# A change to a kernel

A Trainium2 kernel in raw Bass. Each change is traced through the code before it is run; then its result is given, and at the end why.

## The inputs

From the reference program:

~~~python
kernel_name = 'mk_gnn_resnorm_d1_gnn_r16_466f2a'
~~~

The reference program's inputs, by name, type and shape:

~~~text
x: float32 [3125, 128]
src: int32 [100000]
dst: int32 [100000]
edge_type_5: int32 [100000]
L0_gnn_W_Q: float32 [5, 8, 128, 16]
L0_gnn_W_K: float32 [5, 8, 128, 16]
L0_gnn_W_V: float32 [5, 8, 128, 16]
L0_gnn_attn_bias: float32 [5, 8]
L0_gnn_out_proj_w: float32 [128, 128]
L0_gnn_out_proj_b: float32 [128]
L0_gnn_ln_gamma: float32 [128]
L0_gnn_ln_beta: float32 [128]
~~~

## The kernel

This version passes the check below. Parts that the changes do not touch are left out, as marked.

~~~python
import concourse.bass as bass
from concourse import mybir
from contextlib import ExitStack
from dataclasses import dataclass, field
N = 3125
E = 100000
R = 5
H = 8
D = 16
C = 128
NB = 25
NQ = 196
# ... lines 13 to 26 left out
KR = 15
OR = 4
# ... lines 29 to 31 left out
G = 3
STREAM = 66
NW = STREAM
LASTW = NW - 1
QW512 = 512
GH = G * R * H
# ... lines 38 to 49 left out
def turn_of(m):
    if m < 192:
        return m // G, m % G
    if m < NQ:
        return 64 + (m - 192) // 2, (m - 192) % 2
    return STREAM, m - NQ
# ... lines 56 to 58 left out
def home(m):
    if m in (1, 2):
        return KR + m - 1
    if m >= NQ:
        return KR + m - NQ
    return m % KR
# ... lines 65 to 118 left out
PIECES = ((0, 2), (2, 6), (6, 13), (13, NB))
# ... lines 120 to 123 left out
def reach(i, kind):
    lo, hi = {"forward": (0, 512), "backward": (-64, 512), "shift": (-64, 448),
              "total": (-128, 448), "weigh": (-128, 384)}[kind]
    if i == 0:
        lo = 0
    if i == LASTW:
        hi = 576
    return lo, hi
RING = 2048
# ... lines 133 to 140 left out
def total_runs(i):
    return runs(i, *reach(i, "total"), 64, RING, 512)[::-1]
def norm_runs(i):
    return runs(i, *reach(i, "weigh"), 64, RING)
def weigh_runs(i):
    return runs(i, *reach(i, "weigh"), 0, RING)
FORWARD = counts([(i, len(forward_runs(i))) for i in range(NW)])
BACKWARD = counts([(i, len(backward_runs(i))) for i in range(NW)])
SHIFT = counts([(i, len(shift_runs(i))) for i in range(NW)])
SUM = counts([(i, len(sum_runs(i))) for i in range(NW)])
TOTAL = counts([(i, len(total_runs(i))) for i in range(NW)])
NORM = counts([(i, len(norm_runs(i))) for i in range(NW)])
WEIGH = counts([(i, len(weigh_runs(i))) for i in range(NW)])
@dataclass
class Plan:
    turn: dict = field(default_factory=dict)
    shift: dict = field(default_factory=dict)
    total: dict = field(default_factory=dict)
    back: dict = field(default_factory=dict)
    fronts: dict = field(default_factory=dict)
    done: dict = field(default_factory=dict)
# ... lines 162 to 172 stand in the diff
        s = G * i + G if i < 64 else 192 + 2 * (i - 63)
        p.turn[s], p.shift[s + 1], p.total[s + 2] = i, i, i
        if i >= 1:
            p.back[s + 3 if i < LASTW - 1 else s + 2] = [i - 1] if i < LASTW else [i - 1, i, i + 1]
    at = {}
    for f in range(NQ + 2):
        i, g = turn_of(f)
        at[f] = G * i + 10 + g if i < 62 else 196 + (f - 185) // 2
        p.fronts.setdefault(at[f], []).append(f)
    ready = {}
    for d in range(NB):
        last = max(f for f in range(NQ + 2) if low_block(quad_of(f)) <= d <= last_block(quad_of(f)))
        ready[d] = at[last] + 2
    p.order = sorted(range(NB), key=lambda d: (ready[d], d))
    for o, d in enumerate(p.order):
        p.done.setdefault(ready[d], []).append(o)
    o = 0
    for n in SIZES:
        p.groups.append(range(o, o + n))
        o += n
    free = 0
# ... lines 194 to 209 stand in the diff
    with ctx:
        def sb(name, shape, dt=F32):
            return ctx.enter_context(nc.sbuf_tensor(name, shape, dt))
        def ps(name, shape, dt=F32):
            return ctx.enter_context(nc.psum_tensor(name, shape, dt))
        def sem(name):
            return ctx.enter_context(nc.semaphore(name))
        def sems(name, n):
            return [sem(f"{name}{k}") for k in range(n)]
# ... lines 219 to 221 left out
        MX = nc.dram_tensor("MXtab", [ROWS, H], F32).ap()
# ... lines 223 to 227 left out
        wq = sb("wq", [128, R, C])
        xs = sb("xs", [128, NB, C])
        aggT = sb("aggT", [128, NB * 128 + 32])
        hb = sb("hb", [128, 10, C])
# ... lines 232 to 234 left out
        pen = sb("pen", [128, NW + 1, 4, G, R], BF16)
        woT = sb("woT", [128, C])
        small = sb("small", [128, R * H + 3 * C])
        bb = small[:, 0:R * H].rearrange("p (r h) -> p r h", h=H)
        bob, gab, beb = (small[:, R * H + k * C:R * H + (k + 1) * C] for k in range(3))
        ident = sb("ident", [128, 128])
# ... lines 241 to 245 left out
        n0m = sb("n0m", [1, NQ + 2], I32)
        kbm = sb("kbm", [1, NQ + 2], I32)
        flag = sb("flag", [1, 1], I32)
        pp = [ps(f"pp{i}", [128, 512]) for i in range(4)]
        LT = ps("LT", [128, 1024])
# ... lines 251 to 317 left out
        kv = ring[:, :].rearrange("p (s j c) -> p s j c", s=KR + 2, j=4)
# ... lines 319 to 322 left out
        av = room.take([2, 4 * C])
        stc = room.take([R, 3, C], BF16)
        Fb = room.take([RING], parts=GH)
        Xb = room.take([RING], parts=GH)
        Sb = room.take([RING], parts=GH)
        Wb = room.take([RING], parts=GH)
        assert room.off <= POOL
        Mt = sb("Mt", [GH, 640])
        Et = sb("Et", [GH, 640])
        Tt = sb("Tt", [GH, 704])
        Yt = sb("Yt", [GH, 704])
# ... lines 334 to 337 left out
        ohn = sb("ohn", [128, 2, 4, 32])
        LW = sb("LW", [128, 3, 4, G, H])
        LX = sb("LX", [128, 4, G, H])
        LM = sb("LM", [128, 2, 4 * G, R, H])
        npid = sb("npid", [128, 1])
        one = sb("one", [128, 1])
        epst = sb("epst", [128, 1])
        tiny = sb("tiny", [128, 1])
        st = sb("st", [128, 2, 6])
        mv = sb("mv", [128, 2, 10, 2])
        sd = sb("sd", [128, 2, 10])
        vset, counted, pset = sem("vset"), sem("counted"), sem("pset")
        nat_in, typ_in, first_in, edges_in = sem("nat_in"), sem("typ_in"), sem("first_in"), sem("edges_in")
        xT_in, xb_in, clamp_in = sems("xT_in", len(PIECES)), sem("xb_in"), sem("clamp_in")
        kvw_in, qw_in, small_in = sem("kvw_in"), sem("qw_in"), sem("small_in")
        k_lift, v_lift, r4_lift = sem("k_lift"), sem("v_lift"), sem("r4_lift")
        k_packed, v_packed, r4_packed = sem("k_packed"), sem("v_packed"), sem("r4_packed")
        q_lift, q4_lift = sem("q_lift"), sem("q4_lift")
        kv_stored, qf_stored = sems("kv_stored", 2), sems("qf_stored", len(FIRST_Q))
        rk_stored, mt_stored = sem("rk_stored"), sem("mt_stored")
        tick = sem("tick")
        g_fill, g_tri, tab_filled = sem("g_fill"), sem("g_tri"), sem("tab_filled")
        q_packed, q4_packed, qt_stored = sem("q_packed"), sem("q4_packed"), sem("qt_stored")
        qg_lift, qg4_lift = sem("qg_lift"), sem("qg4_lift")
        ga_vec, ga_mm, ga_in, mx_put = sem("ga_vec"), sem("ga_mm"), sem("ga_in"), sem("mx_put")
        gb_vec, gb_mm, gb_in, gb_exp, acc_put = sem("gb_vec"), sem("gb_mm"), sem("gb_in"), sem("gb_exp"), sem("acc_put")
        gc_in, gc_vec, gc_turn = sem("gc_in"), sem("gc_vec"), sem("gc_turn")
        gf_mm, gf_vec, gf_root, gf_out = sem("gf_mm"), sem("gf_vec"), sem("gf_root"), sem("gf_out")
        fast_set = sem("fast_set")
        kv_in = sems("kv_in", 6)
        rk_in, keys_dist, onehot = sems("rk_in", 3), sem("keys_dist"), sem("onehot")
        qwin_in, tq_stored, xq_in = sems("qwin_in", 3), sems("tq_stored", 2), sems("xq_in", 2)
        qsum, qcut = sem("qsum"), sem("qcut")
        q_expanded, q_times_k, logit = sem("q_expanded"), sem("q_times_k"), sem("logit")
        mask_in, spread_out, kept, turned = sems("mask_in", 2), sem("spread_out"), sem("kept"), sem("turned")
        run_max, full_max, below, exped = sem("run_max"), sem("full_max"), sem("below"), sem("exped")
        run_sum, full_sum, logged, normed, weight = (
            sem("run_sum"), sem("full_sum"), sem("logged"), sem("normed"), sem("weight"))
# ... lines 376 to 382 stand in the diff
        plan = schedule()
        def group(o):
            return [g for g, members in enumerate(plan.groups) if o in members][0]
        def quads_until(i):
            return len([m for m in range(NQ) if turn_of(m)[0] <= i])
        def fronts_until(s):
            return sum(len(v) for k, v in plan.fronts.items() if k <= s)
        def parts(ap):
            return ap.rearrange("p (r c) -> p r c", c=C)
        def lift(e, b, to, w, r0, r1):
            return e.matmul(to, xT[:, b * 128:(b + 1) * 128],
# ... lines 394 to 399 left out
        def window(e, regs, table, k, scale, last):
            base = k - k % 8
            n = min(8, last - base)
            if k % 8 == 0:
                e.load(regs[:n], table[0:1, base:base + n])
            return e.snap(regs[k % 8], min_val=0, max_val=(N - 1) * scale)
        def at_ring(buf, i, lo, hi, shift):
            p = (512 * i + lo + shift) % RING
            return buf[:, p:p + hi - lo]
        def turned_at(i, lo, hi):
            p = (512 * i + lo) % 1024
            return LT[0:GH, p:p + hi - lo]
        def mask_at(i, kind, lo, hi, shift):
            if lo >= 512:
# ... lines 414 to 421 stand in the diff
            e.dma_start(natt.rearrange("p c e -> p (c e)"), natural[:, 2 * (MROW + 1):]).then_inc(typ_in, 16)
            e.dma_start(first[:, :], firsts.partition_broadcast(128)).then_inc(first_in, 16)
            e.dma_start(est.rearrange("p k t -> p (k t)"), edges).then_inc(edges_in, 16)
            for g in range(G):
                e.dma_start(clamp[g * R * H:(g + 1) * R * H, :],
                            params[0:R * H].rearrange("(p c) -> p c", c=1)).then_inc(clamp_in, 16)
            for b in range(NB):
# ... lines 429 to 431 left out
                e.dma_start(KV[b * 640:(b + 1) * 640, :].rearrange("(p r) c -> p (r c)", r=R),
# ... lines 433 to 445 left out
            e.dma_start(xs.rearrange("p b c -> p (b c)"), x_b).then_inc(xb_in, 16)
        def sync_general(e):
            e.wait_ge(g_fill, 2)
            e.dma_start(MX.rearrange("(p r) c -> p r c", p=128),
                        fillm[:, None, :].broadcast_to([128, ROWS // 128, H])).then_inc(tab_filled, 16)
# ... lines 451 to 551 left out
        def scalar_setup(e):
# ... lines 553 to 558 left out
            for b in range(NB):
# ... lines 560 to 564 left out
                e.activation(stg[:, b % 2, 0:4, C:2 * C], parts(pp[2 + b % 2][:, :]), ACT.Copy).then_inc(v_packed, 1)
                e.wait_ge(r4_lift, b + 1)
                e.activation(stg[:, b % 2, 4, :], pp[4 + b % 2][:, 0:2 * C], ACT.Copy).then_inc(r4_packed, 1)
        def scalar_general(e):
            for b in range(NB):
# ... lines 570 to 572 left out
                e.activation(stq[:, b % 2, 0:4, 0:C], parts(pp[b % 2][:, :]), ACT.Copy).then_inc(q_packed, 1)
            with e.Fori(0, NT) as i:
                e.wait_ge(gb_vec, i * 8 + 6)
                e.activation(EV[:, C:AW], ex[:, :], ACT.Exp).then_inc(gb_exp, 1)
            for b in range(NB):
                for k in range(2):
                    e.wait_ge(gf_vec, 1 + 13 * b + (4 if k == 0 else 11))
                    e.activation(fsd[:, b % 2:b % 2 + 1], fmv[:, b % 2, 1:2], ACT.Sqrt,
                                 bias=feps[:, 0:1]).then_inc(gf_root, 1)
        def scalar_fast(e):
            def keys(m):
                e.wait_ge(rk_in[m % 3], 16 * (m // 3 + 1))
                if m >= 1:
                    e.wait_ge(onehot, m)
                else:
                    e.wait_ge(fast_set, 1)
                    e.wait_ge(kv_stored[0], 16 * 13)
                    e.wait_ge(kv_stored[1], 16 * 12)
                e.activation(ab[:, :], rkb[:, m % 3, :], ACT.Abs, bias=npid[:, 0:1]).then_inc(keys_dist, 1)
                e.wait_ge(keys_dist, m + 1)
                if m >= OR:
# ... lines 594 to 604 stand in the diff
                    r0, r1 = (0, 4) if half == 0 else (4, R)
                    e.wait_ge(qsum, 6 * n + turn + 1)
# ... lines 607 to 641 stand in the diff
                scalar_general(e)
            with e.Else():
                scalar_fast(e)
        def vector_setup(e):
            e.wait_ge(nat_in, 16)
            e.tensor_copy(fd[:, :, :], natd[:, :, :]).then_inc(vset, 1)
# ... lines 648 to 651 left out
            e.tensor_scalar(mask[:, :, 0, 0:641], differ[:, :, 0:641], LOW, None, ALU.mult).then_inc(vset, 1)
            e.tensor_tensor(reld[:, :, :], fd[:, :, 129:641], fd[:, :, 129:130].broadcast_to([HQ, 2, 512]),
# ... lines 654 to 656 left out
            e.scalar_tensor_tensor(reld[:, :, :], reld[:, :, :], 5.0, natt[:, :, :], ALU.mult, ALU.add).then_inc(vset, 1)
            e.tensor_scalar(pad[:, :, :], fd[:, :, 129:641], float(N), -1000.0, ALU.is_ge, ALU.mult).then_inc(vset, 1)
            e.wait_ge(vset, VSET["pad"])
            e.tensor_tensor(relk.rearrange("p c (j n) -> p c n j", j=4), pad.rearrange("p c (n j) -> p c n j", j=4),
                            reld.rearrange("p c (n j) -> p c n j", j=4), ALU.add).then_inc(vset, 1)
            e.wait_ge(qw_in, 16)
            e.tensor_scalar(wq[:, :, :], wq[:, :, :], 0.25, None, ALU.mult).then_inc(vset, 1)
            e.wait_ge(pset, PSET["id"])
            e.tensor_scalar(negb[:, :], ident[:, :], -1.0, None, ALU.mult).then_inc(vset, 1)
# ... lines 666 to 729 left out
        def vector_general(e):
# ... lines 731 to 822 left out
            for b in range(NB):
# ... lines 824 to 830 left out
                for k in range(2):
# ... lines 832 to 837 left out
                    e.reciprocal(fsd[:, b % 2:b % 2 + 1], fsd[:, b % 2:b % 2 + 1]).then_inc(gf_vec, 1)
                    e.wait_ge(gf_vec, v + 3)
                    e.tensor_scalar(h if k == 0 else res[:, b, :], h, fmv[:, b % 2, 0:1], fsd[:, b % 2:b % 2 + 1],
                                    ALU.subtract, ALU.mult).then_inc(gf_vec, 1)
                    if k == 0:
                        e.wait_ge(gf_vec, v + 4)
                        e.tensor_tensor(h, h, gab[:, :], ALU.mult).then_inc(gf_vec, 1)
                        e.wait_ge(gf_vec, v + 5)
                        e.tensor_tensor(h, h, beb[:, :], ALU.add).then_inc(gf_vec, 1)
                        e.wait_ge(gf_vec, v + 6)
                        e.tensor_tensor(h, h, xs[:, b, :], ALU.add).then_inc(gf_vec, 1)
        def vector_fast(e):
            n0 = [e.alloc_register(f"n0{m}") for m in range(8)]
            e.wait_ge(pset, PSET["pid"])
            e.tensor_scalar(npid[:, :], pid[:, :], -1.0, None, ALU.mult).then_inc(fast_set, 1)
            e.memset(one[:, :], 1.0).then_inc(fast_set, 1)
            e.memset(epst[:, :], EPS).then_inc(fast_set, 1)
            e.memset(tiny[:, :], 1e-12).then_inc(fast_set, 1)
            e.memset(LW[:, :, :, :, :], 0.0).then_inc(fast_set, 1)
            e.memset(LX[:, :, :, :], 0.0).then_inc(fast_set, 1)
            e.wait_ge(clamp_in, G * 16)
            e.tensor_scalar(clamp[:, :], clamp[:, :], -1.0, NEG, ALU.mult, ALU.add).then_inc(fast_set, 1)
            e.memset(aggT[:, :], 0.0).then_inc(fast_set, 1)
            e.wait_ge(fast_set, 8)
            e.wait_ge(small_in, 2 * 16)
            for n in range(len(FIRST_Q)):
                e.wait_ge(qf_stored[n], 16)
            for s in range(plan.steps):
# ... lines 866 to 871 stand in the diff
                    e.wait_ge(full_max, BACKWARD[i])
                    if i >= 2:
                        e.wait_ge(normed, NORM[i - 2])
                    for a, b in shift_runs(i):
                        e.scalar_tensor_tensor(at_ring(Xb, i, a, b, 64), Mt[:, a - base:b - base], clamp[:, 0:1],
                                               turned_at(i, a, b), ALU.max, ALU.subtract).then_inc(below, 1)
                if s in plan.total:
                    i = plan.total[s]
                    base, end = reach(i, "total")
                    e.wait_ge(run_sum, SUM[i])
                    if i >= 1:
                        e.wait_ge(normed, NORM[i - 1])
                    for k, (a, b) in enumerate(total_runs(i)):
                        if k:
                            e.wait_ge(full_sum, (TOTAL[i - 1] if i else 0) + k)
                        e.tensor_tensor_scan(
                            Tt[:, a - base:b - base][:, ::-1], mask_at(i, 1, a, b, 1)[:, ::-1],
                            at_ring(Sb, i, a, b, 64)[:, ::-1], 0.0 if k == 0 else Tt[:, b - base:b - base + 1],
                            ALU.mult, ALU.max).then_inc(full_sum, 1)
                if s < NQ:
                    e.wait_ge(q_expanded, s + 1)
                    e.wait_ge(kv_in[s % 6], 64 * (s // 6 + 1))
                    if s >= 1:
                        e.wait_ge(logit, s)
                    e.tensor_tensor(
                        prod[:, :].rearrange("p (j c) -> p j c", j=4),
# ... lines 898 to 914 stand in the diff
                    q = quad_of(f)
                    e.tensor_tensor(
                        ohn[:, f % 2, :, :], reln[:, 4 * q:4 * q + 4, None].broadcast_to([128, 4, 32]),
                        io32[:, None, :].broadcast_to([128, 4, 32]), ALU.is_equal).then_inc(nodes, 1)
                if s < NQ:
                    i, g = turn_of(s)
                    e.wait_ge(q_times_k, s + 1)
                    if i >= 3:
                        e.wait_ge(spread_out, i - 2)
                    if i == 3:
                        e.wait_ge(kept, 1)
                    e.tensor_reduce(LW[:, i % 3, :, g, :], prod[:, :].rearrange("p (j h d) -> p j h d", j=4, d=D),
                                    AX.X, ALU.add).then_inc(logit, 1)
                if o is not None:
# ... lines 929 to 943 stand in the diff
                    e.wait_ge(mask_in[i % 2], 48 * (i // 2 + 1))
                    if i == LASTW:
                        e.wait_ge(mask_in[(i + 1) % 2], 48 * ((i + 1) // 2 + 1))
                    if i >= 3:
                        e.wait_ge(full_max, BACKWARD[i - 3])
                    for k, (a, b) in enumerate(forward_runs(i)):
                        if i or k:
                            e.wait_ge(run_max, (FORWARD[i - 1] if i else 0) + k)
                        e.tensor_tensor_scan(
                            at_ring(Fb, i, a, b, 0), mask_at(i, 0, a, b, 0), turned_at(i, a, b),
                            at_ring(Fb, i, a - 1, a, 0) if i or k else LOW, ALU.add, ALU.max).then_inc(run_max, 1)
                if s in plan.turn:
                    i = plan.turn[s]
                    base, end = reach(i, "backward")
                    e.wait_ge(run_max, FORWARD[i])
                    if i >= 1:
                        e.wait_ge(below, SHIFT[i - 1])
                    for k, (a, b) in enumerate(backward_runs(i)):
                        if k:
                            e.wait_ge(full_max, (BACKWARD[i - 1] if i else 0) + k)
                        e.tensor_tensor_scan(
                            Mt[:, a - base:b - base][:, ::-1], mask_at(i, 0, a, b, 1)[:, ::-1],
# ... lines 966 to 997 stand in the diff
                    e.bn_stats(st[:, 0, :], hb[:, d % 10, :]).then_inc(mean1, 1)
                    e.wait_ge(mean1, 2 * d + 1)
                    e.bn_aggr(mv[:, 0, d % 10, :], st[:, 0, :]).then_inc(mean1, 1)
                if s in plan.shift:
                    i = plan.shift[s]
                    base = reach(i, "shift")[0]
                    e.wait_ge(exped, i + 1)
                    if i >= 3:
                        e.wait_ge(full_sum, TOTAL[i - 3])
                    for k, (a, b) in enumerate(sum_runs(i)):
                        if i or k:
                            e.wait_ge(run_sum, (SUM[i - 1] if i else 0) + k)
# ... lines 1010 to 1045 stand in the diff
            vector_setup(e)
            with e.If(way(e)):
                vector_general(e)
            with e.Else():
                vector_fast(e)
        def gpsimd_setup(e):
            e.memset(ident[:, :], 0.0).then_inc(pset, 1)
            e.wait_ge(pset, PSET["id0"])
            e.affine_select(out=ident[:, :], in_=ident[:, :], compare_op=ALU.not_equal, fill=1.0, base=0,
                            pattern=[[-1, 128]], channel_multiplier=1).then_inc(pset, 1)
            e.iota(pid[:, :], [[0, 1]], base=0, channel_multiplier=1,
                   allow_small_or_imprecise_dtypes=True).then_inc(pset, 1)
            e.iota(io32[:, :], [[1, 32]], base=0, channel_multiplier=0,
                   allow_small_or_imprecise_dtypes=True).then_inc(pset, 1)
            e.memset(ones[:, :], 1.0).then_inc(pset, 1)
            for k in range(2):
                for lo, hi, value in LIMITS[k]:
                    e.memset(lims[0:1, k, lo:hi], float(value)).then_inc(pset, 1)
        def gpsimd_general(e):
# ... lines 1065 to 1072 left out
            with e.Fori(0, NT) as i:
# ... lines 1074 to 1080 left out
                e.indirect_dma_start(MX, bass.IndirectOffsetOnAxis(wi[:, 0:1], 0), gmx[:, :], None).then_inc(mx_put, 16)
            with e.Fori(0, NT) as i:
                e.wait_ge(gb_vec, i * 8 + 4)
                e.sem_inc(tick, 1)
                e.indirect_dma_start(gkv[:, :], None, KV, bass.IndirectOffsetOnAxis(gvi[:, 0:1], 0)).then_inc(gb_in, 16)
                e.indirect_dma_start(gm[:, :], None, MX, bass.IndirectOffsetOnAxis(gki[:, 0:1], 0)).then_inc(gb_in, 16)
                e.indirect_dma_start(ga[:, :], None, ACC, bass.IndirectOffsetOnAxis(gki[:, 0:1], 0)).then_inc(gb_in, 16)
                e.wait_ge(gb_vec, i * 8 + 8)
                e.sem_inc(tick, 1)
                e.indirect_dma_start(ACC, bass.IndirectOffsetOnAxis(wi[:, 0:1], 0), up[:, :], None).then_inc(acc_put, 16)
        def gpsimd_fast(e):
            for m in range(NQ):
# ... lines 1093 to 1095 left out
                if m >= KR:
                    e.wait_ge(weighed, m - KR + 1)
# ... lines 1098 to 1101 left out
                for j in range(4):
                    e.indirect_dma_start(
                        kv[:, home(m), j, :], None, KV,
                        bass.IndirectOffsetOnAxis(kvi[:, 4 * q + j:4 * q + j + 1], 0)).then_inc(kv_in[m % 6], 16)
        def gpsimd(e):
            gpsimd_setup(e)
            with e.If(way(e)):
# ... lines 1109 to 1117 stand in the diff
            e.wait_ge(kvw_in, 16)
            for b in range(NB):
                for k, (lo, _) in enumerate(PIECES):
                    if b == lo:
                        e.wait_ge(xT_in[k], 16)
                if b >= 2:
                    e.wait_ge(k_packed, b - 1)
                lift(e, b, pp[b % 2][:, :], W[:, 0, :, :], 0, 4).then_inc(k_lift, 1)
                if b >= 2:
                    e.wait_ge(v_packed, b - 1)
                lift(e, b, pp[2 + b % 2][:, :], W[:, 1, :, :], 0, 4).then_inc(v_lift, 1)
                if b >= 2:
                    e.wait_ge(r4_packed, b - 1)
                lift(e, b, pp[4 + b % 2][:, 0:C], W[:, 0, :, :], 4, 5)
                lift(e, b, pp[4 + b % 2][:, C:2 * C], W[:, 1, :, :], 4, 5).then_inc(r4_lift, 1)
                if b == COUNT:
                    e.wait_ge(vset, VSET["v3r"])
                    e.wait_ge(pset, PSET["ones"])
                    e.matmul(pp[7][0:1, 256:260], ones[0:HQ, :], viol[:, :], start=True, stop=True).then_inc(counted, 1)
                for n, at in enumerate(EARLY):
                    q = FIRST_Q[n]
                    if b == at[0]:
# ... lines 1140 to 1143 left out
                        lift(e, q, pp[6][:, :], wq, 0, 4).then_inc(q_lift, 1)
# ... lines 1145 to 1147 left out
        def tensor_general(e):
# ... lines 1149 to 1161 left out
            with e.Fori(0, NT) as i:
# ... lines 1163 to 1165 left out
                for h in range(H):
                    last = e.matmul((LB0, LB1)[h // 4][:, (h % 4) * 128:(h % 4 + 1) * 128],
                                    lg[:, h:h + 1].broadcast_to([128, 128]), ident[:, :], start=True, stop=True)
                last.then_inc(ga_mm, 1)
            with e.Fori(0, NT) as i:
                e.wait_ge(gb_vec, i * 8 + 1)
                e.matmul(KR_, gkc[:, 0:1].broadcast_to([128, 128]), ident[:, :], start=True, stop=True).then_inc(gb_mm, 1)
                e.wait_ge(gb_vec, i * 8 + 7)
                e.matmul(TT, eq[:, :], EV[:, :], start=True, stop=True).then_inc(gb_mm, 1)
            for b in range(NB):
                e.wait_ge(gc_vec, 9 * b + 8)
                e.transpose(pp[4][:, 0:128], cg[:, :], ident[:, :]).then_inc(gc_turn, 1)
            e.wait_ge(gc_vec, 9 * NB)
            e.wait_ge(small_in, 2 * 16)
            for b in range(NB):
                e.wait_ge(gf_vec, 1 + (13 * (b - 1) + 1 if b else 0))
                e.matmul(pp[6][:, 0:128], aggT[:, b * 128:(b + 1) * 128], woT[:, :], start=True,
                         stop=True).then_inc(gf_mm, 1)
        def tensor_fast(e):
            def queries(m):
# ... lines 1186 to 1189 left out
                for j in range(4):
                    for k in range(3):
                        last = e.matmul(pp[2 + m % 2][:, j * C:(j + 1) * C], ohr[:, m % OR, j * C:(j + 1) * C],
                                        qwin[:, m % 2, k * C:(k + 1) * C], start=(k == 0), stop=(k == 2))
                last.then_inc(q_expanded, 1)
            def turn(i, n):
                to = LT[0:GH, 512 * (i % 2):512 * (i % 2) + 4 * n].rearrange("p (n j) -> p n j", j=4)
                e.wait_ge(spread_out, i + 1)
# ... lines 1198 to 1217 stand in the diff
                for j in range(4):
                    last = e.matmul(to[0:m, :, j, :],
# ... lines 1220 to 1234 stand in the diff
                P = pp[1][:, 0:(r1 - r0) * C]
                if n or turn:
                    e.wait_ge(qcut, 6 * n + turn)
                if part == 0:
                    e.wait_ge(xq_in[n % 2], 16 * (n // 2 + 1))
                    e.matmul(P, xqT[:, n % 2, :], wq[:, r0:r1, :].rearrange("p r c -> p (r c)"), start=True,
# ... lines 1241 to 1248 left out
            e.wait_ge(fast_set, 8)
            queries(0)
            for s in range(plan.steps):
                if s + 1 < NQ:
                    queries(s + 1)
                if s in plan.turn:
                    i = plan.turn[s]
# ... lines 1256 to 1276 stand in the diff
            tensor_setup(e)
            with e.If(way(e)):
                tensor_general(e)
            with e.Else():
                tensor_fast(e)
# ... lines 1282 to 1300 left out
def kernel(**inputs):
# ... lines 1302 to 1325 left out
    args = [nc.dram_tensor(n, a.shape, mybir.dt.from_np(a.dtype), kind="ExternalInput").ap() for n, a in arrays.items()]
    args.append(nc.dram_tensor("out_0", (N, C), F32, kind="ExternalOutput").ap())
# ... lines 1328 to 1330 left out
~~~

## The check

Each version is built for the chip and then run in the instruction-level simulator with its race detector on. The run must end, and the outputs must be finite and agree with the reference within bounds. A version can fail by a data race, a semaphore race, a deadlock, NaN or inf, wrong values, a read of memory that it has not written, or a refusal by the build. The simulator fills memory that was never written with NaN and refuses most reads of bytes that still belong to an earlier tile. The race detector takes semaphore waits and drains, with what follows from them, as order. Queue order serves between TensorE's matmuls and transposes, except in the row-tile case below; on another engine it does not order a compute instruction's write after an earlier compute instruction's read, whatever the distance. It also counts as data races, when nothing orders them, two engines on one PSUM bank and 32-partition quadrant, reads included; two matmuls from different row tiles of one tiling mode into one bank and quadrant; and two Pool instructions in which different Q7 cores both read or both write the same 16 partitions, the cores being counted from each operand's start partition. A wait on an engine's compute instruction covers its earlier compute instructions. Most reads of SBUF or PSUM bytes last written under another tensor's name are refused, padding included.

## Change 1, to the kernel above

~~~diff
--- before.py
+++ after.py
@@ -162,11 +162,10 @@
     order: list = field(default_factory=list)
     groups: list = field(default_factory=list)
     root: dict = field(default_factory=dict)
-    inverse: dict = field(default_factory=dict)
     norm1: dict = field(default_factory=dict)
     norm2: dict = field(default_factory=dict)
     steps: int = 0
-SIZES = (5, 5, 5, 4, 1, 5)
+SIZES = (5, 5, 5, 4, 1, 1, 1, 1, 1, 1)
 def schedule():
     p = Plan()
     for i in range(NW):
@@ -194,16 +193,14 @@
     for g, members in enumerate(p.groups):
         n = len(members)
         s = max(ready[p.order[members[-1]]] + 1, free)
-        p.root[s] = (g, 1)
-        p.inverse[s + 1] = (g, 1)
+        p.root.setdefault(s, []).append((g, 1))
         for k in range(n):
-            p.norm1[s + 2 + k] = members[k]
-        k = s + 2 + n
-        p.root[k] = (g, 2)
-        p.inverse[k + 1] = (g, 2)
-        p.norm2[k + 1] = list(members)
-        free = k + 2
+            p.norm1[s + 1 + k] = members[k]
+        p.root.setdefault(s + n, []).append((g, 2))
+        p.norm2[s + n + 1] = list(members)
+        free = s + n
     p.steps = max(*p.fronts, *p.norm2) + 3
+    assert all(len(v) <= 3 for v in p.done.values()) and all(len(v) <= 2 for v in p.fronts.values())
     return p
 def build(nc, x_t, x_b, w_kv, w_q, w_o, params, edges, natural, firsts, out):
     ctx = ExitStack()
@@ -376,7 +373,7 @@
         attn, nodes, weighed, collected, added = (
             sem("attn"), sem("nodes"), sem("weighed"), sem("collected"), sem("added"))
         projected, resid, mean1 = sem("projected"), sem("resid"), sem("mean1")
-        root_done, inverse_done = sem("root_done"), sem("inverse_done")
+        root_log, root_done = sem("root_log"), sem("root_done")
         n1_done, g1_done, g2_done, stat2, mean2, n2_done = (
             sem("n1_done"), sem("g1_done"), sem("g2_done"), sem("stat2"), sem("mean2"), sem("n2_done"))
         out_put = sems("out_put", 10)
@@ -414,8 +411,11 @@
                 i, lo, hi = i + 1, lo - 512, hi - 512
             return mk[:, i % 2, kind, 128 + shift + lo:128 + shift + hi]
         def bank_of(n):
-            return pp[{63: 2, 64: 3, 66: 1}.get(n, 7)]
-        sums = (pp[0], pp[6])
+            return pp[{64: 2, 65: 3, 66: 1}.get(n, 6 + n % 2)]
+        def sums_at(k):
+            return pp[0][:, 32 * k:32 * (k + 1)]
+        def project_at(k):
+            return pp[0][:, 128 * (k + 1):128 * (k + 2)]
         def sync_setup(e):
             e.dma_start(W.rearrange("p k r c -> p (k r c)"), w_kv).then_inc(kvw_in, 16)
             e.dma_start(natd.rearrange("p c e -> p (c e)"), natural[:, 0:2 * (MROW + 1)]).then_inc(nat_in, 16)
@@ -594,11 +594,7 @@
                     e.wait_ge(q_expanded, m - OR + 1)
                 e.wait_ge(fast_set, 2)
                 e.activation(ohr[:, m % OR, :], ab[:, :], ACT.Relu, bias=one[:, 0:1], scale=-1.0).then_inc(onehot, 1)
-            keys(0)
-            keys(1)
-            for s in range(plan.steps):
-                if s + 2 < NQ:
-                    keys(s + 2)
+            def take_q(s):
                 n, turn = divmod(s, QSTEPS)
                 if turn < 6 and n < len(LATER_Q):
                     half, part = divmod(turn, 3)
@@ -607,35 +603,51 @@
                     if n >= 1:
                         e.wait_ge(tq_stored[(n - 1) % 2], 16 * ((n - 1) // 2 + 1))
                     e.activation(stc[:, r0:r1, part, :], parts(pp[1][:, 0:(r1 - r0) * C]), ACT.Copy).then_inc(qcut, 1)
+            def exp_shift(i):
+                lo, hi = reach(i, "shift")
+                e.wait_ge(below, SHIFT[i])
+                if i >= 1:
+                    e.wait_ge(run_sum, SUM[i - 1])
+                e.activation(Et[:, 0:hi - lo], at_ring(Xb, i, lo, hi, 64), ACT.Exp, scale=-1.0).then_inc(exped, 1)
+            def log_total(i):
+                lo, hi = reach(i, "weigh")
+                e.wait_ge(full_sum, TOTAL[i])
+                e.wait_ge(fast_set, 4)
+                e.activation(Tt[:, 0:hi - lo], Tt[:, 0:hi - lo], ACT.Ln, bias=tiny[0:GH, 0:1]).then_inc(logged, 1)
+            def exp_weigh(i):
+                lo, hi = reach(i, "weigh")
+                e.wait_ge(normed, NORM[i])
+                for a, b in weigh_runs(i):
+                    if i >= 4:
+                        e.wait_ge(attn, i - 3)
+                    e.activation(at_ring(Wb, i, a, b, 0), Yt[:, a - lo:b - lo], ACT.Exp, scale=-1.0).then_inc(weight, 1)
+            def root(g, k):
+                lo, hi = plan.groups[g][0], plan.groups[g][-1] + 1
+                y = sd[:, k - 1, lo % 10:(hi - 1) % 10 + 1]
+                if k == 1:
+                    e.wait_ge(mean1, 2 * hi)
+                else:
+                    e.wait_ge(mean2, hi)
+                e.wait_ge(fast_set, 3)
+                e.activation(y, mv[:, k - 1, lo % 10:(hi - 1) % 10 + 1, 1], ACT.Ln, bias=epst[:, 0:1]).then_inc(root_log, 1)
+                e.wait_ge(root_log, 2 * g + k)
+                e.activation(y, y, ACT.Exp, scale=-0.5).then_inc(root_done, 1)
+            e.preload_act_table_set("natural_log_exp_and_others")
+            keys(0)
+            keys(1)
+            for s in range(plan.steps):
+                if s >= 1:
+                    take_q(s - 1)
                 if s in plan.shift:
-                    i = plan.shift[s]
-                    lo, hi = reach(i, "shift")
-                    e.wait_ge(below, SHIFT[i])
-                    if i >= 1:
-                        e.wait_ge(run_sum, SUM[i - 1])
-                    e.activation(Et[:, 0:hi - lo], at_ring(Xb, i, lo, hi, 64), ACT.Exp, scale=-1.0).then_inc(exped, 1)
+                    exp_shift(plan.shift[s])
                 if s in plan.total:
-                    i = plan.total[s]
-                    lo, hi = reach(i, "weigh")
-                    e.wait_ge(full_sum, TOTAL[i])
-                    e.wait_ge(fast_set, 4)
-                    e.activation(Tt[:, 0:hi - lo], Tt[:, 0:hi - lo], ACT.Ln, bias=tiny[0:GH, 0:1]).then_inc(logged, 1)
-                    e.wait_ge(normed, NORM[i])
-                    for a, b in weigh_runs(i):
-                        if i >= 4:
-                            e.wait_ge(attn, i - 3)
-                        e.activation(at_ring(Wb, i, a, b, 0), Yt[:, a - lo:b - lo], ACT.Exp,
-                                     scale=-1.0).then_inc(weight, 1)
-                if s in plan.root:
-                    g, k = plan.root[s]
-                    lo, hi = plan.groups[g][0], plan.groups[g][-1] + 1
-                    if k == 1:
-                        e.wait_ge(mean1, 2 * hi)
-                    else:
-                        e.wait_ge(mean2, hi)
-                    e.wait_ge(fast_set, 3)
-                    e.activation(sd[:, k - 1, lo % 10:(hi - 1) % 10 + 1], mv[:, k - 1, lo % 10:(hi - 1) % 10 + 1, 1],
-                                 ACT.Sqrt, bias=epst[:, 0:1]).then_inc(root_done, 1)
+                    log_total(plan.total[s])
+                if s + 2 < NQ:
+                    keys(s + 2)
+                if s in plan.total:
+                    exp_weigh(plan.total[s])
+                for g, k in plan.root.get(s, []):
+                    root(g, k)
         def scalar(e):
             scalar_setup(e)
             with e.If(way(e)):
@@ -866,6 +878,22 @@
                 o = plan.norm1.get(s)
                 if o is not None:
                     y = hb[:, o % 10, :]
+                if s - 2 in plan.fronts or s - 1 in plan.done:
+                    if projects_until(s - 1):
+                        e.wait_ge(projected, projects_until(s - 1))
+                    e.wait_ge(collected, fronts_until(s - 2))
+                for k, f in enumerate(plan.fronts.get(s - 2, [])):
+                    lo, hi = (1, 32) if f in (1, 2) else (0, 1) if f >= NQ else (0, 32)
+                    to = aggT[:, bass.ds(window(e, n0, n0m, f, 1, NQ + 2), 32)][:, lo:hi]
+                    if f:
+                        e.wait_ge(added, f)
+                    e.tensor_tensor(to, to, sums_at(k)[:, lo:hi], ALU.add).then_inc(added, 1)
+                for k, d in enumerate(plan.done.get(s - 1, [])):
+                    e.wait_ge(xb_in, 16)
+                    if d >= 10:
+                        e.wait_ge(n2_done, d - 9)
+                        e.wait_ge(out_put[d % 10], 16 * (d // 10))
+                    e.tensor_tensor(hb[:, d % 10, :], project_at(k), xs[:, plan.order[d], :], ALU.add).then_inc(resid, 1)
                 if s in plan.shift:
                     i = plan.shift[s]
                     base = reach(i, "backward")[0]
@@ -898,17 +926,9 @@
                         pp[2 + s % 2][:, :].rearrange("p (j c) -> p j c", j=4),
                         kv[:, home(s), :, 0:C], ALU.mult).then_inc(q_times_k, 1)
                 if o is not None:
-                    e.wait_ge(inverse_done, 2 * group(o) + 1)
+                    e.wait_ge(root_done, 2 * group(o) + 1)
                     e.scalar_tensor_tensor(y, y, mv[:, 0, o % 10, 0:1], gab[:, :], ALU.subtract,
                                            ALU.mult).then_inc(n1_done, 1)
-                for d in plan.done.get(s, []):
-                    k = plan.done[s].index(d)
-                    e.wait_ge(projected, d + 1)
-                    e.wait_ge(xb_in, 16)
-                    if d >= 10:
-                        e.wait_ge(n2_done, d - 9)
-                        e.wait_ge(out_put[d % 10], 16 * (d // 10))
-                    e.tensor_tensor(hb[:, d % 10, :], project_at(s, k), xs[:, plan.order[d], :], ALU.add).then_inc(resid, 1)
                 for f in plan.fronts.get(s, []):
                     if f >= 2:
                         e.wait_ge(collected, f - 1)
@@ -929,15 +949,40 @@
                     e.wait_ge(n1_done, o + 1)
                     e.scalar_tensor_tensor(y, y, sd[:, 0, o % 10:o % 10 + 1], xs[:, plan.order[o], :], ALU.mult,
                                            ALU.add).then_inc(g1_done, 1)
-                if s in plan.total:
-                    i = plan.total[s]
-                    base = reach(i, "weigh")[0]
-                    e.wait_ge(logged, i + 1)
-                    if i >= 1:
-                        e.wait_ge(weight, WEIGH[i - 1])
-                    for a, b in norm_runs(i):
-                        e.tensor_tensor(Yt[:, a - base:b - base], at_ring(Xb, i, a, b, 64), Tt[:, a - base:b - base],
-                                        ALU.add).then_inc(normed, 1)
+                if s + 1 in plan.turn:
+                    i = plan.turn[s + 1]
+                    last = quads_until(i)
+                    e.wait_ge(logit, last)
+                    if i >= 2:
+                        e.wait_ge(turned, i - 1)
+                    e.tensor_tensor(
+                        LM[:, i % 2, :, :, :],
+                        LW[:, i % 3, :, :, :].rearrange("p j g h -> p (j g) h")[:, :, None, :].broadcast_to([128, 12, R, H]),
+                        pen[:, i, :, :, :].rearrange("p j g r -> p (j g) r")[:, :, :, None].broadcast_to([128, 12, R, H]),
+                        ALU.add).then_inc(spread_out, 1)
+                    if i == 0:
+                        e.tensor_copy(LX[:, :, 0:2, :], LW[:, 0, :, 1:3, :]).then_inc(kept, 1)
+                    if i == LASTW:
+                        e.wait_ge(kept, 1)
+                        e.wait_ge(turned, i)
+                        e.tensor_tensor(
+                            LM[:, (i + 1) % 2, :, :, :],
+                            LX.rearrange("p j g h -> p (j g) h")[:, :, None, :].broadcast_to([128, 12, R, H]),
+                            pen[:, NW, :, :, :].rearrange("p j g r -> p (j g) r")[:, :, :, None].broadcast_to([128, 12, R, H]),
+                            ALU.add).then_inc(spread_out, 1)
+                for f in plan.fronts.get(s, []):
+                    i, g = turn_of(f)
+                    e.wait_ge(attn, i + 1)
+                    if f >= 2:
+                        e.wait_ge(collected, f - 1)
+                    e.tensor_tensor(
+                        av[:, f % 2, :].rearrange("p (j h d) -> p j h d", j=4, d=D),
+                        kv[:, home(f), :, C:2 * C].rearrange("p j (h d) -> p j h d", d=D),
+                        bank_of(i)[:, 32 * g:32 * g + 32].rearrange("p (j h) -> p j h", j=4)[:, :, :, None].broadcast_to(
+                            [128, 4, H, D]), ALU.mult).then_inc(weighed, 1)
+                if o is not None:
+                    e.wait_ge(g1_done, o + 1)
+                    e.tensor_tensor(y, y, beb[:, :], ALU.add).then_inc(g2_done, 1)
                 if s in plan.turn:
                     i = plan.turn[s]
                     e.wait_ge(turned, i + 1 if i < LASTW else i + 2)
@@ -966,32 +1011,18 @@
                             at_ring(Fb, i, a, b, 0)[:, ::-1], LOW if k == 0 else Mt[:, b - base:b - base + 1],
                             ALU.add, ALU.max).then_inc(full_max, 1)
                 if o is not None:
-                    e.wait_ge(g1_done, o + 1)
-                    e.tensor_tensor(y, y, beb[:, :], ALU.add).then_inc(g2_done, 1)
-                for f in plan.fronts.get(s, []):
-                    i, g = turn_of(f)
-                    e.wait_ge(attn, i + 1)
-                    if f >= 2:
-                        e.wait_ge(collected, f - 1)
-                    e.tensor_tensor(
-                        av[:, f % 2, :].rearrange("p (j h d) -> p j h d", j=4, d=D),
-                        kv[:, home(f), :, C:2 * C].rearrange("p j (h d) -> p j h d", d=D),
-                        bank_of(i)[:, 32 * g:32 * g + 32].rearrange("p (j h) -> p j h", j=4)[:, :, :, None].broadcast_to(
-                            [128, 4, H, D]), ALU.mult).then_inc(weighed, 1)
-                if o is not None:
                     e.wait_ge(g2_done, o + 1)
                     e.bn_stats(st[:, 1, :], y).then_inc(stat2, 1)
-                for f in plan.fronts.get(s - 1, []):
-                    lo, hi = (1, 32) if f in (1, 2) else (0, 1) if f >= NQ else (0, 32)
-                    to = aggT[:, bass.ds(window(e, n0, n0m, f, 1, NQ + 2), 32)][:, lo:hi]
-                    e.wait_ge(collected, f + 1)
-                    if f:
-                        e.wait_ge(added, f)
-                    e.tensor_tensor(to, to, sums[f % 2][:, lo:hi], ALU.add).then_inc(added, 1)
-                if o is not None:
-                    e.wait_ge(stat2, o + 1)
-                    e.bn_aggr(mv[:, 1, o % 10, :], st[:, 1, :]).then_inc(mean2, 1)
-                for d in plan.done.get(s, []):
+                if s in plan.total:
+                    i = plan.total[s]
+                    base = reach(i, "weigh")[0]
+                    e.wait_ge(logged, i + 1)
+                    if i >= 1:
+                        e.wait_ge(weight, WEIGH[i - 1])
+                    for a, b in norm_runs(i):
+                        e.tensor_tensor(Yt[:, a - base:b - base], at_ring(Xb, i, a, b, 64), Tt[:, a - base:b - base],
+                                        ALU.add).then_inc(normed, 1)
+                for d in plan.done.get(s - 1, []):
                     e.wait_ge(resid, d + 1)
                     if d:
                         e.wait_ge(mean1, 2 * d)
@@ -1010,36 +1041,12 @@
                         e.tensor_tensor_scan(
                             at_ring(Sb, i, a, b, 64), mask_at(i, 1, a, b, 0), Et[:, a - base:b - base],
                             at_ring(Sb, i, a - 1, a, 64) if i or k else 0.0, ALU.mult, ALU.add).then_inc(run_sum, 1)
-                if s + 1 in plan.turn:
-                    i = plan.turn[s + 1]
-                    last = quads_until(i)
-                    e.wait_ge(logit, last)
-                    if i >= 2:
-                        e.wait_ge(turned, i - 1)
-                    e.tensor_tensor(
-                        LM[:, i % 2, :, :, :],
-                        LW[:, i % 3, :, :, :].rearrange("p j g h -> p (j g) h")[:, :, None, :].broadcast_to([128, 12, R, H]),
-                        pen[:, i, :, :, :].rearrange("p j g r -> p (j g) r")[:, :, :, None].broadcast_to([128, 12, R, H]),
-                        ALU.add).then_inc(spread_out, 1)
-                    if i == 0:
-                        e.tensor_copy(LX[:, :, 0:2, :], LW[:, 0, :, 1:3, :]).then_inc(kept, 1)
-                    if i == LASTW:
-                        e.wait_ge(kept, 1)
-                        e.wait_ge(turned, i)
-                        e.tensor_tensor(
-                            LM[:, (i + 1) % 2, :, :, :],
-                            LX.rearrange("p j g h -> p (j g) h")[:, :, None, :].broadcast_to([128, 12, R, H]),
-                            pen[:, NW, :, :, :].rearrange("p j g r -> p (j g) r")[:, :, :, None].broadcast_to([128, 12, R, H]),
-                            ALU.add).then_inc(spread_out, 1)
-                if s in plan.inverse:
-                    g, k = plan.inverse[s]
-                    lo, hi = plan.groups[g][0], plan.groups[g][-1] + 1
-                    e.wait_ge(root_done, 2 * g + k)
-                    e.reciprocal(sd[:, k - 1, lo % 10:(hi - 1) % 10 + 1],
-                                 sd[:, k - 1, lo % 10:(hi - 1) % 10 + 1]).then_inc(inverse_done, 1)
+                if o is not None:
+                    e.wait_ge(stat2, o + 1)
+                    e.bn_aggr(mv[:, 1, o % 10, :], st[:, 1, :]).then_inc(mean2, 1)
                 for d in plan.norm2.get(s, []):
                     m = d % 10
-                    e.wait_ge(inverse_done, 2 * group(d) + 2)
+                    e.wait_ge(root_done, 2 * group(d) + 2)
                     e.tensor_scalar(hb[:, m, :], hb[:, m, :], mv[:, 1, m, 0:1], sd[:, 1, m:m + 1], ALU.subtract,
                                     ALU.mult).then_inc(n2_done, 1)
         def vector(e):
@@ -1109,9 +1116,6 @@
                 gpsimd_general(e)
             with e.Else():
                 gpsimd_fast(e)
-        def project_at(s, k):
-            f = fronts_until(s - 2)
-            return sums[(f + 1) % 2][:, 128 * (k + 1):128 * (k + 2)]
         def projects_until(s):
             return sum(len(v) for k, v in plan.done.items() if k <= s)
         def tensor_setup(e):
@@ -1198,20 +1202,20 @@
                 if i >= 1:
                     e.wait_ge(below, SHIFT[min(i, LASTW) - 1])
                 for j in range(4):
-                    last = e.matmul(to[:, :, j],
-                                    LM[:, i % 2, :, :, :].rearrange("p a r h -> p (a r h)")[:, j * GH:(j + 1) * GH],
-                                    ident[:, 0:n], start=True, stop=True)
+                    last = e.transpose(to[:, :, j],
+                                       LM[0:n, i % 2, :, :, :].rearrange("p a r h -> p (a r h)")[:, j * GH:(j + 1) * GH],
+                                       ident[0:n, 0:n])
                 last.then_inc(turned, 1)
             def back(n):
                 e.wait_ge(weight, WEIGH[min(n + 1, LASTW)])
-                if n == 63:
+                if n == 64:
                     e.wait_ge(q_times_k, NQ - 1)
-                elif n == 64:
+                elif n == 65:
                     e.wait_ge(q_times_k, NQ)
                 elif n == 66:
                     e.wait_ge(qcut, 6 * len(LATER_Q))
-                elif n >= 1:
-                    e.wait_ge(weighed, quads_until(n - 1) if n < 63 else quads_until(62))
+                elif n >= 2:
+                    e.wait_ge(weighed, quads_until(n - 2))
                 to = bank_of(n)[:, 0:96].rearrange("p (g j h) -> p g j h", g=G, j=4)
                 p = 512 * n % RING
                 m = 128 if n < 66 else 16
@@ -1220,15 +1224,18 @@
                                     Wb[:, p:p + 4 * m].rearrange("p (n j) -> p n j", j=4)[:, :, j],
                                     sel.rearrange("p g h -> p (g h)"), start=True, stop=True)
                 last.then_inc(attn, 1)
-            def collect(f):
+            def collect(f, to):
                 e.wait_ge(weighed, f + 1)
                 e.wait_ge(nodes, f + 1)
-                if f >= 2:
-                    e.wait_ge(added, f - 1)
                 for j in range(4):
-                    last = e.matmul(sums[f % 2][:, 0:32], av[:, f % 2, j * C:(j + 1) * C], ohn[:, f % 2, j, :],
+                    last = e.matmul(to, av[:, f % 2, j * C:(j + 1) * C], ohn[:, f % 2, j, :],
                                     start=(j == 0), stop=(j == 3))
                 last.then_inc(collected, 1)
+            def project(d, to):
+                b = plan.order[d]
+                e.matmul(to, aggT[:, b * 128:(b + 1) * 128], woT[:, :], start=True, stop=False)
+                e.matmul(to, one[0:1, 0:1].broadcast_to([1, 128]), bob[0:1, :], start=False,
+                         stop=True).then_inc(projected, 1)
             def make_q(n, turn):
                 half, part = divmod(turn, 3)
                 r0, r1 = (0, 4) if half == 0 else (4, R)
@@ -1256,21 +1263,18 @@
                     turn(i, 128)
                     if i == LASTW:
                         turn(i + 1, 16)
+                if s - 1 in plan.fronts or s in plan.done:
+                    if fronts_until(s - 2):
+                        e.wait_ge(added, fronts_until(s - 2))
+                    if projects_until(s - 1):
+                        e.wait_ge(resid, projects_until(s - 1))
+                for k, d in enumerate(plan.done.get(s, [])):
+                    project(d, project_at(k))
+                for k, f in enumerate(plan.fronts.get(s - 1, [])):
+                    collect(f, sums_at(k))
                 n, part = divmod(s, QSTEPS)
                 if part < 6 and n < len(LATER_Q):
                     make_q(n, part)
-                for k, d in enumerate(plan.done.get(s, [])):
-                    e.wait_ge(added, fronts_until(s - 2))
-                    if projects_until(s - 1):
-                        e.wait_ge(resid, projects_until(s - 1))
-                    b = plan.order[d]
-                    e.matmul(project_at(s, k), aggT[:, b * 128:(b + 1) * 128], woT[:, :], start=True, stop=False)
-                    e.matmul(project_at(s, k), one[0:1, 0:1].broadcast_to([1, 128]), bob[0:1, :], start=False,
-                             stop=True).then_inc(projected, 1)
-                for f in plan.fronts.get(s - 1, []):
-                    if projects_until(s):
-                        e.wait_ge(resid, projects_until(s) if f > plan.fronts[s - 1][0] else projects_until(s - 1))
-                    collect(f)
                 for i in plan.back.get(s, []):
                     back(i)
         def tensor(e):
~~~

### Trace

1. The hunks, in order.
 - Plan drops `inverse`. SIZES becomes (5,5,5,4,1,1,1,1,1,1), which sums to 25 = NB.
 - `root` holds lists, norm1 starts at s+1, norm2 sits at s+n+1, and two asserts are added.
 - Semaphore `root_log` replaces `inverse_done`.
 - `bank_of` alternates pp[6] and pp[7], with turns 64, 65, 66 in pp[2], pp[3], pp[1]. `sums_at` and `project_at` both lie in pp[0].
 - Scalar: `take_q` one step later, Ln/Exp for Sqrt, a preloaded table set, a new order.
 - Vector: adds and residuals move to the start of the following step. Spread, weighed, norm, mean2 and `g2_done` move within a step, and the reciprocal goes.
 - Tensor: `turn` uses transposes, `back` has a new wait, and project/collect share one guard.

2. Schedule. Group g has root 1 at s, norm1 at s+1..s+n, root 2 at s+n, norm2 at s+n+1, then `free = s + n`. The next group's norm1 starts at s+n+1 or later, so no key collides. If both roots share step s+n, (g,2) is appended before (g+1,1). Increments therefore run (0,1),(0,2),(1,1)..., and the waits 2g+1 and 2g+2 match. Fronts: f=185 at 195, 186 at 196, 187 and 188 at 197, 191 and 192 at 199, 197 at 202. At most two share a step. At most three projections per step rests on lines left out, but the old `project_at` also had only three 128-column places. That closes the asserts as far as the lines show.

3. Could Vector and Tensor meet in bank pp[0]? Sums take columns 0..63, projections 128..511. Tensor step s writes fronts of s-1 and done of s, after `added >= fronts_until(s-2)` and `resid >= projects_until(s-1)`. Those counts cover all reads in Vector steps up to s. Vector step s+1 reads exactly those writes, after `projected >= projects_until(s)` and `collected >= fronts_until(s-1)`. Both guards use the same condition one step apart. The whole bank is handed over each time, so columns do not matter.

4. Does `start=True` spoil a neighbour in pp[0]? The Trainium skill's PSUM page says that a first matmul clears bits over the bank, not data. Each projection finishes its two matmuls before the next group, and collect runs its four together. No open group is interrupted, and finished data stay readable.

5. `back` and its banks. back(n) for n >= 2 waits `weighed >= quads_until(n-2)`, the last readers of the same bank. back(2), step 15, needs fronts 0..2, issued at 10..12. back(62), step 195, needs 183, reached at 192. back(63), step 196, needs 186, where f=185 runs at 195. Turn 64 uses pp[2], last read for quad 194, and `q_times_k >= 195` covers it. Turn 65 uses pp[3] and waits 196. Turn 66 uses pp[1] after all qcut. Setup reads of pp[6] come before scalar or vector work that `weight` already follows. Banks are closed.

6. Could the new order deadlock? Vector step s begins by waiting on Tensor step s-1's collects. Those need Vector s-2's weighed values and the adds at the start of Vector s-1. Nodes in a two-front step wait for f-2 and f-1, collected one Tensor step earlier. Tensor's wait on residuals is met at the head of the same Vector step, before fronts or turns. No loop forms.

7. Tail, where turn and total share a step. Step 196: Vector waits turned 66, then 67 for LASTW, which Tensor gives at the start of step 196, before back(63). Norm 64 follows, then Scalar's exp_weigh(64), which lets back(63) go. f=186 at Vector 196 needs attn 63, given by back(62) at 195. Step 198: back(64..66) waits for total 65, whose norm in Vector 198 needs only attn 64, given at 196. Fronts at 199 need attn 65. The tail runs.

8. Scalar. take_q(s-1) opens step s, and make_q in Tensor step s waits for that piece. Scalar step s-1 needs Vector s-1, which needs Tensor s-1 at most. keys(s+1) run in Scalar s-1 before exp_weigh, so queries(s+1) are served. The store of later q blocks slips one step. Its slack depends on the omitted QSTEPS and sync lines; the printed lines show no cycle.

9. Root values. Ln(var+eps) followed by Exp at scale -0.5 gives the reciprocal root. The in-place Exp waits `root_log` 2g+k. Reuse of sd and mv ten rows later follows n2_done d-9, waited at the residual, then mean1 or mean2. st[:,1] is rewritten after g2_done, which covers the preceding bn_aggr. Accuracy: the Trainium skill's ScalarE page gives a few hundred ulp for exp, small here. It also lists exp and ln together in `natural_log_exp_and_others`, with cheap functions in each set. The preload method itself is a builder call whose definition is not printed.

10. Transpose. `LM[0:n]` is [n,120], identity [n,n], output [120,n] in fp32 with step 4. This equals the old product with ident[:,0:n]. The skill restricts odd placement to 1- and 2-byte transposes, so fp32 lands as addressed. For n=16 only the first row tile is used. Turn 66 enters LT's bank 0 after `below >= SHIFT[64]`, as before.

11. Moved spread. At s=3i+2 it follows the tensor_reduce for that step's last quad and waits logit. LM reuse waits turned i-1, and at LASTW turned 65, given at step 194. Norm now follows the turn scan; Tt and Xb keep the `normed` waits before their later writes, and Yt keeps the `weight` wait. `window` is still called once per f in order. Adds into aggT keep `added >= f`, and projection waits for `fronts_until(s-2)`, matching ready = at+2.

12. Weighing: no fault survives. The riskiest access is the shared pp[0], closed by the paired waits on added/resid and collected/projected. What remains is the unseen preload call and q-store slack. The forecast is a pass.

Verdict before the run: it passes the check (chance of passing: 82 in 100).

### Result

The version passed the check. It also gave the right result on a Trainium2 chip.

## Why change 1 passed

A near version failed with a data race:

~~~text
PsumBankConflict: PSUM bank conflict (core 0): DVE READ(pp0) and the earlier PE WRITE(pp0) both use PSUM bank 0, partitions 0-31, and nothing orders them: the earlier instruction is PE instruction #844 and engine DVE is only synchronized with PE instructions through #843.
Prior Instruction I-18250 :  PE Matmult out=[dt.float32@pp0_set+128:[[512, 128], [1, 128]]] in=[dt.float32@woT_set:[[128, 128], [1, 128]], dt.float32@aggT_set:[[3232, 128], [1, 128]]] start_tensor_calc=True stop_tensor_calc=False tile_size=(128, 128) tile_position=(0, 0) 
[cut]
~~~

From that version to this one:

~~~diff
--- before.py
+++ after.py
@@ -879,13 +879,15 @@
                 if o is not None:
                     y = hb[:, o % 10, :]
+                if s - 2 in plan.fronts or s - 1 in plan.done:
+                    if projects_until(s - 1):
+                        e.wait_ge(projected, projects_until(s - 1))
+                    e.wait_ge(collected, fronts_until(s - 2))
                 for k, f in enumerate(plan.fronts.get(s - 2, [])):
                     lo, hi = (1, 32) if f in (1, 2) else (0, 1) if f >= NQ else (0, 32)
                     to = aggT[:, bass.ds(window(e, n0, n0m, f, 1, NQ + 2), 32)][:, lo:hi]
-                    e.wait_ge(collected, f + 1)
                     if f:
                         e.wait_ge(added, f)
                     e.tensor_tensor(to, to, sums_at(k)[:, lo:hi], ALU.add).then_inc(added, 1)
                 for k, d in enumerate(plan.done.get(s - 1, [])):
-                    e.wait_ge(projected, d + 1)
                     e.wait_ge(xb_in, 16)
                     if d >= 10:
@@ -1267,8 +1269,8 @@
                     if projects_until(s - 1):
                         e.wait_ge(resid, projects_until(s - 1))
+                for k, d in enumerate(plan.done.get(s, [])):
+                    project(d, project_at(k))
                 for k, f in enumerate(plan.fronts.get(s - 1, [])):
                     collect(f, sums_at(k))
-                for k, d in enumerate(plan.done.get(s, [])):
-                    project(d, project_at(k))
                 n, part = divmod(s, QSTEPS)
                 if part < 6 and n < len(LATER_Q):
~~~

The easiest break is `pp[0]`, one PSUM bank that holds the two `sums_at` slices (columns 0 to 63) and the three `project_at` slices (columns 128 to 511). Disjoint columns give no protection: the check counts two engines on one bank and quadrant, and the PSUM skill page states the same rule for the chip.

In Tensor step s, `added` and `resid` hold the writes until Vector's reads are over. In the other direction, Vector step s+1 waits `projected >= projects_until(s)` and `collected >= fronts_until(s-1)` before its first read of the bank. Every projection and collect of Tensor step s is therefore finished.

The near version collected first and projected second, and its Vector waited `collected, f + 1` just before each sum was read. That wait reaches no further than that front's collect. The message shows a DVE read of `pp0` synchronized through PE #843, against #844, a matmul of `aggT` and `woT` to `pp0_set+128`, which is `project_at(0)`. The reading instruction is not printed; likely it is the add from `sums_at(k)`.

This version takes both waits up front and issues projections before collects, so, where a collect follows in the same step, the `collected` wait also covers that step's projections. Either the paired waits or that order with the collect wait would cover this pair (variants not run).

The trace in hindsight. The forecast was right. Step 3 decided it, with the waits that really guard the bank, though it passed over the issue order of projections and collects.

False details:
- Step 1, "two asserts are added": the diff adds one `assert` with two conditions joined by `and`.
- Step 5, "back(n) for n >= 2 waits": true for 2 to 63; 64 to 66 wait on `q_times_k` or `qcut`, as the same step says further on.
- Step 6, "collected one Tensor step earlier": front 188 at Vector step 197 needs front 186, collected in Tensor step 197.
- Step 7, "turned 66, then 67": for turn 65 the code has one wait, for 67. "needs only attn 64": the norm itself waits on `logged` and `weight`; the need for attn 64 comes from fronts 189 and 190 earlier in that queue. "Fronts at 199 need attn 65": front 192 does, front 191 needs only attn 64.
- Step 11, "At s=3i+2": true for turns 0 to 63; the spreads of turns 64 and 65 come at steps 193 and 195.

Steps 2, 5 and 8 leaned partly on left-out lines, step 9 on the unseen preload. The run settles that the preload builds and the later-q stores do not hang.

To carry over. When sums and projections are packed into one PSUM bank, check that the reader's wait covers every matmul already issued into that bank and quadrant, not just the one whose columns it reads.
